# A change to a kernel

A Trainium2 kernel in Tile for eight cores. Each change is traced through the code before it is run; then its result is given, and at the end why.

## The inputs

The reference program's inputs, by name, type and shape, before any split over the cores:

~~~text
x: bfloat16 [2708, 128]
adj: bfloat16 [2708, 2708]
L0_gnn_Wq: bfloat16 [128, 128]
L0_gnn_bq: bfloat16 [128]
L0_gnn_Wk: bfloat16 [128, 128]
L0_gnn_bk: bfloat16 [128]
L0_gnn_Wv: bfloat16 [128, 128]
L0_gnn_bv: bfloat16 [128]
L0_gnn_Ws: bfloat16 [128, 128]
L0_gnn_bs: bfloat16 [128]
L0_gnn_Wb: bfloat16 [384, 1]
L1_gnn_msg_w: bfloat16 [128, 256]
L1_gnn_msg_b: bfloat16 [128]
L1_gnn_upd_w: bfloat16 [128, 256]
L1_gnn_upd_b: bfloat16 [128]
L1_gnn_ln_w: bfloat16 [128]
L1_gnn_ln_b: bfloat16 [128]
~~~

## The kernel

This version passes the check below. Parts that the changes do not touch are left out, as marked.

~~~python
import numpy as np
import ml_dtypes
from concourse import mybir
import concourse.bass as bass
N = 2708
D = 128
NP = 8
R = 113
CS = 341
NT = NP * CS
NB = 11
G = NT // NB
GP = CS // NB
TT = 13
NPS = 5
SL = TT * 128
KT = [(0, 5), (5, 9), (9, 13)]
GRP = [([0], 0, 5, 636), ([1, 2], 5, 13, 1020)]
BIG = -1e30
CAP = 2000.0
MAGIC = 1.5 * 2.0 ** 23
Alu = mybir.AluOpType
Act = mybir.ActivationFunctionType
AX = mybir.AxisListType
F32 = mybir.dt.float32
F16 = mybir.dt.float16
BF = mybir.dt.bfloat16
I32 = mybir.dt.int32
U32 = mybir.dt.uint32
U16 = mybir.dt.uint16
def input_shard_spec():
    return {}
def _consts():
# ... lines 34 to 44 left out
    f32[:, 0:88] = np.tile((np.arange(NB) != 0).astype(np.float32), 8)[None, :]
# ... lines 46 to 49 left out
    f32[:, 115:203] = np.tile(np.arange(NB, dtype=np.int32), 8)[None, :].view(np.float32)
    ids = np.arange(8, dtype=np.float32).reshape(8, 1)
    return b16.astype(ml_dtypes.bfloat16), f32, ids
def pieces(a, b):
    return [(o, min(512, b - o)) for o in range(a, b, 512)]
def kernel(tc, ins, outs):
    nc = tc.nc
    V, S, P, PE, SY = nc.vector, nc.scalar, nc.gpsimd, nc.tensor, nc.sync
    out = outs[0]
    x, adj = ins["x"], ins["adj"]
    cb, cf, cid = _consts()
    db, df, did = (nc.inline_tensor(a, name=n) for a, n in ((cb, "cb"), (cf, "cf"), (cid, "cid")))
    with tc.sbuf_pool(name="w", bufs=1) as w, tc.sbuf_pool(name="wk", bufs=2) as wk, \
            tc.psum_pool(name="ps", bufs=1) as ps:
        def psum(tag, shape, dt=F32, bufs=1):
            return ps.tile(shape, dt, name=tag, tag=tag, bufs=bufs)
        bc = w.tile([128, 776], BF, name="bc")
        fc = w.tile([128, 204], F32, name="fc")
        xs = w.tile([128, 3, 1024], BF, name="xs")
        adjt = [w.tile([128, NT], BF, name=f"adjt{t}") for t in range(3)]
        xo = w.tile([128, 3, D], BF, name="xo")
        S.dma_start(out=bc[:], in_=db[:, :])
# ... lines 72 to 87 left out
        Wq = w.tile([128, 2, D], BF, name="Wqs")
        Wk = w.tile([128, D], BF, name="Wk")
        Wv = w.tile([128, D], BF, name="Wv")
        brow = w.tile([1, 5, D], BF, name="brow")
# ... lines 92 to 96 left out
        bkc16 = w.tile([128, 1], BF, name="bkc16")
# ... lines 98 to 100 left out
        Wb3 = w.tile([128, 3, D], BF, name="Wb3")
        SY.dma_start(out=Wb3[:], in_=ins["L0_gnn_Wb"][:, :].rearrange("(k f) o -> (o k) f", k=3).partition_broadcast(128))
        mw = w.tile([128, 256], BF, name="mw")
        uw = w.tile([128, 256], BF, name="uw")
# ... lines 105 to 108 left out
        lnw = w.tile([128, 2, D], BF, name="lnw")
        SY.dma_start(out=lnw[:, 0, :], in_=ins["L1_gnn_ln_w"][:].partition_broadcast(128))
        SY.dma_start(out=lnw[:, 1, :], in_=ins["L1_gnn_ln_b"][:].partition_broadcast(128))
        pidc = w.tile([128, 1], F32, name="pidc")
        SY.dma_start(out=pidc[:], in_=did[bass.DynSlice(pid, 1), :].rearrange("a b -> (a b)").partition_broadcast(128))
        ident = bc[:, 0:128]
        tri = bc[:, 128:256]
        tri1 = bc[:, 256:384]
        bow = bc[:, 384:512]
# ... lines 118 to 125 left out
        dum = w.tile([128, 512], BF, name="dum")
        V.memset(dum[:], 0.0)
        sm = ps.tile([128, 512], F32, name="sm")
        pk = ps.tile([128, 512], F32, name="pk")
        pk2 = ps.tile([128, 512], F32, name="pk2")
        pdum = psum("pf", [128, 512], F32, NPS)
        for _ in range(13):
# ... lines 133 to 136 left out
        capt = w.tile([128, G], F16, name="capt")
        V.memset(capt[:], CAP - 40.0)
        magic = w.tile([128, 2], F32, name="magic")
        V.memset(magic[:, 0:1], MAGIC)
        V.memset(magic[:, 1:2], -MAGIC)
        onesb = w.tile([1, 128], BF, name="onesb")
        V.memset(onesb[:], 1.0)
        iE0 = w.tile([128, 640], F16, name="iE0")
        P.iota(iE0[:], [[1, 640]], base=0, channel_multiplier=0, allow_small_or_imprecise_dtypes=True)
        iE = w.tile([128, 640], F16, name="iE")
        V.tensor_scalar(iE[:], iE0[:], 0.5, None, Alu.add)
        xT = w.tile([128, NP, CS], BF, name="xT")
        P.memset(xT[:, :, 339:341], 0.0)
        xe = w.tile([128, SL, 1], BF, name="xe")
        for (_, k0, k1, gn) in GRP:
            P.memset(xe[:, k0 * 128 + gn:k1 * 128, :], 0.0)
        mhalf = w.tile([128, 1], F32, name="mhalf")
        P.memset(mhalf[:], -0.5)
        epsc = w.tile([128, 1], F32, name="epsc")
        P.memset(epsc[:], 1e-5)
        x1oT = w.tile([128, CS], BF, name="x1oT")
        P.memset(x1oT[:, 339:341], 0.0)
        x1c = w.tile([128, 3, 128], BF, name="x1c")
        P.memset(x1c[:, :, R:128], 0.0)
        st = [w.tile([128, 648], BF, name=f"st{t}") for t in range(3)]
        for t in range(3):
            E = (KT[t][1] - KT[t][0]) * 128
            P.memset(st[t][:, E:E + 1], 1.0)
        wsb = [w.tile([128, G + 1], F16, name=f"wsb{t}") for t in range(3)]
        R2 = [w.tile([128, G + 1], F16, name=f"R2{t}") for t in range(3)]
# ... lines 167 to 169 left out
        sid = w.tile([128, NB + 1, 128], F16, name="sid")
# ... lines 171 to 173 left out
        halfr = w.tile([1, 128 + G], F16, name="halfr")
        P.memset(halfr[0:1, 0:128], -1023.5)
        P.memset(halfr[0:1, 128:128 + G], 1.0)
        R3 = w.tile([128, 3, 2], F16, name="R3")
        idf = w.tile([128, 64], F32, name="idf")
        V.tensor_copy(idf[:], ident[:, 0:64])
        def warm(n):
            pd = psum("pf", [128, 512], F32, NPS)
            for _ in range(n):
                PE.matmul(pd[:], dum[:, 0:128], dum[:], start=True, stop=True)
        def table(q0):
            pt = psum("pf", [128, 2, 512], BF, NPS)
            for q in range(2):
                for ct in range(3):
                    n = 128 if ct < 2 else 83
                    PE.transpose(pt[:, q, ct * 128:ct * 128 + n], xs[0:n, ct, (q0 + q) * 128:(q0 + q + 1) * 128],
                                 ident[0:n, 0:n])
            (S.copy if q0 < 4 else V.tensor_copy)(xT[:, q0:q0 + 2, 0:339], pt[:, :, 0:339])
        ST = w.tile([128, SL], F16, name="ST")
        Sm = w.tile([128, TT, 128], BF, name="Sm")
        idxw = w.tile([128, TT * 8], U16, name="idxw")
        Gs = w.tile([128, TT], F32, name="Gs")
        V2 = w.tile([128, TT], F32, name="V2")
        bs = w.tile([128, TT], F32, name="bs")
        ro = w.tile([128, TT, 2], F32, name="ro")
        tot = w.tile([128, 3], F16, name="tot")
        offs = w.tile([128, 3, 3], F32, name="offs")
        R1 = [w.tile([128, 512], F16, name=f"R1{t}") for t in range(3)]
        mask = [w.tile([128, NT], BF, name=f"mask{t}") for t in range(3)]
        def pkv(t):
            return pk2[:, 0:G] if t == 2 else pk[:, t * 256:t * 256 + G]
        clt = [w.tile([128, 640], F16, name=f"cl{t}") for t in range(3)]
        def masks(t):
            V.tensor_scalar(mask[t][0:R, :], adjt[t][0:R, :], 0.0, None, Alu.not_equal)
        def words(t, a=0, b=NB + 2):
            mv = mask[t][0:R, :].rearrange("p (c q) -> p q c", q=8)
            for i in range(a, b):
                if i == 0:
                    PE.matmul(pkv(t), halfr[0:1, 0:128], halfr[0:1, 128:128 + G], start=True, stop=False)
                else:
                    PE.matmul(pkv(t), sid[0:R, i - 1, :], mv[:, :, (i - 1) % NB::NB], start=False, stop=(i == NB + 1))
        def counts(t):
            mf = wk.tile([128, G], F32, name="mf")
            S.activation(mf[:], pkv(t), Act.Identity, bias=magic[:, 0:1], scale=1.0 / 2048)
            with nc.allow_low_precision(reason="counts are integers, exact up to the slot capacity"):
                S.activation(R2[t][:, 1:G + 1], mf[:], Act.Identity, bias=magic[:, 1:2], accum_out=tot[:, t:t + 1])
            P.tensor_scalar(offs[:, t, 2:3], tot[:, t:t + 1], 0.5, None, Alu.mult)
        def prefix(t):
            PE.matmul(sm[:, 2 * t:2 * t + 1], tri, tot[:, t:t + 1], start=True, stop=True)
            PE.matmul(sm[:, 2 * t + 1:2 * t + 2], tri1, tot[:, t:t + 1], start=True, stop=True)
            V.tensor_scalar(offs[:, t, 0:2], sm[:, 2 * t:2 * t + 2], CAP, -CAP, Alu.min, Alu.max)
            P.tensor_copy(R1[t][:, 0:1], offs[:, t, 0:1])
            P.tensor_copy(R3[:, t, 1:2], offs[:, t, 0:1])
        def dist(t):
            k0, k1 = KT[t]
            E = (k1 - k0) * 128
            cl = clt[t]
            S.activation(cl[:, 0:E], iE[:, 0:E], Act.Abs, bias=offs[:, t, 1:2])
        def select(t):
            k0, k1 = KT[t]
            E = (k1 - k0) * 128
            V.tensor_tensor_scan(R1[t][:, 1:G], capt[:, 0:G - 1], R2[t][:, 1:G], offs[:, t, 0:1], Alu.min, Alu.add)
            V.tensor_scalar(ST[:, k0 * 128:k1 * 128], clt[t][:, 0:E], offs[:, t, 2:3], None, Alu.is_lt)
        def starts(t):
            E = (KT[t][1] - KT[t][0]) * 128
            P.tensor_scalar(st[t][:, 0:E], iE0[:, 0:E], offs[:, t, 0:1], None, Alu.is_equal)
        def diffs(t):
            V.scalar_tensor_tensor(wsb[t][:, 1:G + 1], pkv(t), 1.0 / 2048, R2[t][:, 1:G + 1], Alu.mult, Alu.subtract)
            V.tensor_tensor(R1[t][:, G:2 * G], wsb[t][:, 1:G + 1], wsb[t][:, 0:G], Alu.subtract)
        def fetch(t, a, b):
            for k in range(a, b):
                lh = ST[:, k * 128:(k + 1) * 128]
                pf = psum("pf", [128, 512], F32, NPS)
                PE.matmul(pf[:, 0:2 * G], lh, R1[t][:, 0:2 * G], start=True, stop=False)
                PE.matmul(pf[:, G:2 * G], lh, R2[t][:, 0:G], start=False, stop=True)
                sg = wk.tile([128, G], BF, name="sg", bufs=3)
                S.activation(sg[:], pf[:, 0:G], Act.Sign, bias=ebias[:, k:k + 1], scale=-1.0,
                             accum_out=Gs[:, k:k + 1])
                jk = wk.tile([128, G], BF, name="jk")
                V.scalar_tensor_tensor(jk[:], sg[:], 1.0, pf[:, G:2 * G], Alu.add, Alu.mult,
                                       accum_out=V2[:, k:k + 1])
        def rowof(t):
            k0, k1 = KT[t]
            for k in range(k0, k1):
                PE.matmul(sm[:, 8 + 2 * k:10 + 2 * k], ST[:, k * 128:(k + 1) * 128], R3[:, t, :], start=True, stop=True)
            V.tensor_copy(ro[:, k0:k1, :], sm[:, 8 + 2 * k0:8 + 2 * k1].rearrange("p (t c) -> p t c", c=2))
        def decode(grp):
            tiles, k0, k1, gn = grp
            T = k1 - k0
            sl = slice(k0, k1)
            Vi = wk.tile([128, 8], I32, name="Vi")
            V.tensor_scalar(Vi[:, 0:T], V2[:, sl], 1024.0, 1023.5, Alu.mult, Alu.add)
            kin = wk.tile([128, 8], F32, name="kin")
            V.tensor_tensor(kin[:, 0:T], ecol[:, sl], ro[:, sl, 1], Alu.subtract)
            yield
            cx = wk.tile([128, 8], I32, name="cx")
            V.tensor_scalar(cx[:, 0:T], Vi[:, 0:T], 11, None, Alu.arith_shift_right)
            bits = wk.tile([128, 8, NB], I32, name="bits")
            V.tensor_tensor(bits[:, 0:T, :], Vi[:, 0:T].unsqueeze(2).to_broadcast([128, T, NB]),
                            shf[:, 0:T, :], Alu.logical_shift_right)
            yield
            V.tensor_scalar(bits[:, 0:T, :], bits[:, 0:T, :], 1, None, Alu.bitwise_and)
            V.tensor_tensor(kin[:, 0:T], kin[:, 0:T], cx[:, 0:T], Alu.subtract)
            yield
            cb_ = wk.tile([128, 8, NB], F32, name="cb_")
            V.tensor_tensor_scan(cb_[:, 0:T, :].rearrange("p t b -> p (t b)"), nfirst[:, 0:T * NB],
                                 bits[:, 0:T, :].rearrange("p t b -> p (t b)"), 0.0, Alu.mult, Alu.add)
            yield
            V.tensor_tensor(cb_[:, 0:T, :], cb_[:, 0:T, :], kin[:, 0:T].unsqueeze(2).to_broadcast([128, T, NB]),
                            Alu.is_le)
            yield
            V.tensor_reduce(bs[:, sl], cb_[:, 0:T, :], AX.X, Alu.add)
            yield
            jf = wk.tile([128, 8], F16, name="jf")
            V.scalar_tensor_tensor(jf[:, 0:T], Gs[:, sl], NB * 0.5, bs[:, sl], Alu.mult, Alu.add)
            yield
            rw = wk.tile([128, 8, 8], F16, name="rw")
            V.tensor_tensor(rw[:, 0:T, :], jf[:, 0:T].unsqueeze(2).to_broadcast([128, T, 8]),
                            blk.unsqueeze(1).to_broadcast([128, T, 8]), Alu.mult)
            yield
            pw = sm[:, 40 + k0 * 8:40 + k1 * 8]
            PE.matmul(pw[:, 0:T * 8], wrapm, rw[:, 0:T, :].rearrange("p t q -> p (t q)"), start=True, stop=True)
            V.tensor_scalar(idxw[:, k0 * 8:k1 * 8], pw[:, 0:T * 8], float(NB * (G - 2) // 2), float(NT - 1),
                            Alu.add, Alu.min)
        def gather(grp, table):
            tiles, k0, k1, gn = grp
            P.indirect_copy(xe[:, k0 * 128:k0 * 128 + gn, :], table[:].rearrange("p q (c o) -> p (q c) o", o=1),
                            idxw[:, k0 * 8:k1 * 8], True)
        P.tensor_copy(R3[:, :, 0], rid.to_broadcast([128, 3]))
        Qs = w.tile([128, SL], F16, name="Qs")
        xoT = w.tile([128, 3, 128], BF, name="xoT")
        qs = w.tile([128, 3, D], F16, name="qs")
        xr = w.tile([128, 3, D], F32, name="xr")
        wT = w.tile([128, 4, D], BF, name="wT")
        def own():
            pt = psum("pf", [128, 1024], BF, NPS)
            for t in range(3):
                PE.transpose(pt[:, t * 128:(t + 1) * 128], xo[:, t, :], ident)
            S.copy(xoT[:].rearrange("p t f -> p (t f)"), pt[:, 0:384])
        def queries():
            for a, dst in ((0, qs), (1, xr)):
                pq = psum("pf", [128, 4, 128], F32, NPS)
                PE.matmul(pq[:, 0:3, :], onesb[:], brow[0:1, a:a + 1, :].to_broadcast([1, 3, D]), start=True, stop=False)
                for t in range(3):
                    PE.matmul(pq[:, t, :], xoT[:, t, :], Wq[:, a, :], start=False, stop=(t == 2))
                S.copy(dst[:], pq[:, 0:3, :])
        def weights():
            pt = psum("pf", [128, 1024], BF, NPS)
            for k in range(4):
                src = (mw if k < 2 else uw)[:, (k % 2) * 128:(k % 2) * 128 + 128]
                PE.transpose(pt[:, k * 128:(k + 1) * 128], src, ident)
            S.copy(wT[:].rearrange("p t f -> p (t f)"), pt[:, 0:512])
        Qs = w.tile([128, SL], F16, name="Qs")
        def qedge(grp):
            tiles, k0, k1, gn = grp
            for t in tiles:
                a, b = KT[t]
                for (o, n) in pieces(a * 128, b * 128):
                    pq = psum("pf", [128, 512], F32, NPS)
                    PE.matmul(pq[:, 0:n], qs[:, t, :], ST[:, o:o + n], start=True, stop=True)
                    S.copy(Qs[:, o:o + n], pq[:, 0:n])
        brkA = w.tile([8, 640], F32, name="brkA")
        brkB = w.tile([64, 512], F32, name="brkB")
        def breaks(grp):
            tiles, k0, k1, gn = grp
            M, E, brk = (8, 640, brkA) if len(tiles) == 1 else (64, 512, brkB)
            for (o, n) in pieces(0, E):
                pb = psum("pf", [128, 512], F32, NPS)
                for i, t in enumerate(tiles):
                    lo = E - o - n + 1
                    PE.matmul(pb[0:M, 0:n], mkw[:, 64 - 32 * i:64 - 32 * i + M], st[t][:, o:o + n],
                              start=(i == 0), stop=False)
                    PE.matmul(pb[0:M, 0:n], mkw[:, 60 - 32 * i:60 - 32 * i + M], st[t][:, lo:lo + n][:, ::-1],
                              start=False, stop=(i == len(tiles) - 1))
                S.copy(brk[:, o:o + n], pb[0:M, 0:n])
        def onehot(grp):
            tiles, k0, k1, gn = grp
            for k in range(k0, k1):
                V.tensor_scalar(Sm[:, k, :], iE0[:, 1:129], ro[:, k, 0:1], None, Alu.is_equal)
        ET = mybir.EngineType
        with tc.manual_schedule(engines={ET.PE, ET.DVE, ET.Activation, ET.Pool}):
# ... lines 355 to 375 left out
            fetch(0, 2, 3)
# ... lines 377 to 382 left out
            for q0 in range(0, NP, 2):
                table(q0)
            dA = decode(GRP[0])
            next(dA)
            for k in range(5, 9):
                fetch(1, k, k + 1)
                next(dA)
            rowof(1)
            for k in range(9, 12):
                fetch(2, k, k + 1)
                next(dA)
            for _ in dA:
                pass
            gather(GRP[0], xT)
            fetch(2, 12, 13)
            rowof(2)
            for _ in decode(GRP[1]):
                pass
            gather(GRP[1], xT)
        own()
        queries()
        starts(0)
        starts(1)
        starts(2)
        bkc = w.tile([128, 1], F32, name="bkc")
        P.tensor_copy(bkc[:], bkc16[:])
        qedge(GRP[0])
        breaks(GRP[0])
        onehot(GRP[0])
        weights()
        qedge(GRP[1])
        breaks(GRP[1])
        onehot(GRP[1])
        nw13 = w.tile([128, D], F32, name="nw13")
        w23 = w.tile([128, D], F32, name="w23")
        nzx = w.tile([128, 3], F32, name="nzx")
        P.tensor_tensor(nw13[:], Wb3[:, 0, :], Wb3[:, 2, :], Alu.add)
        P.tensor_scalar(nw13[:], nw13[:], -1.0, None, Alu.mult)
        P.tensor_tensor(w23[:], Wb3[:, 2, :], Wb3[:, 1, :], Alu.subtract)
        jk2 = w.tile([128, 3, D], F32, name="jk2")
        for t in range(3):
            V.scalar_tensor_tensor(jk2[:, t, :], xr[:, t, :], 1.0, w23[:], Alu.mult, Alu.mult, accum_out=nzx[:, t:t + 1])
        x1 = w.tile([128, 3, D], F32, name="x1")
        x1b = w.tile([128, 3, D], BF, name="x1b")
        SC = float(1.0 / np.sqrt(32.0))
        mv0 = w.tile([128, 3, 2], F32, name="mv0")
        rs0 = w.tile([128, 3], F32, name="rs0")
        def layer0(grp):
            tiles, k0, k1, gn = grp
            nt, T = len(tiles), k1 - k0
            s0, s1 = k0 * 128, k1 * 128
            TK = T // nt
            M, E, brk = (8, 640, brkA) if nt == 1 else (64, 512, brkB)
            xeT = xe[:].rearrange("p e o -> p (e o)")
            pr = wk.tile([128, 1024], BF, name="pr")
            for (o, n) in pieces(s0, s1):
                pkk = psum("pf", [128, 512], F32, NPS)
                PE.matmul(pkk[:, 0:n], Wk[:], xeT[:, o:o + n], start=True, stop=True)
                V.scalar_tensor_tensor(pr[:, o - s0:o - s0 + n], pkk[:, 0:n], bkc[:], Qs[:, o:o + n],
                                       Alu.add, Alu.mult)
            fb = wk.tile([64, 640], F32, name="fb")
            prev = BIG
            for (o, n) in pieces(0, E):
                pl = psum("pf", [128, 512], F32, NPS)
                for i, t in enumerate(tiles):
                    pi = pr[:, i * 512:i * 512 + E]
                    lo = E - o - n
                    PE.matmul(pl[0:M, 0:n], bow[:, 64 - 32 * i:64 - 32 * i + M], pi[:, o:o + n],
                              start=(i == 0), stop=False)
                    PE.matmul(pl[0:M, 0:n], bow[:, 60 - 32 * i:60 - 32 * i + M], pi[:, lo:lo + n][:, ::-1],
                              start=False, stop=(i == nt - 1))
                V.tensor_tensor_scan(fb[0:M, o:o + n], brk[:, o:o + n], pl[0:M, 0:n], prev, Alu.add, Alu.max)
                prev = fb[0:M, o + n - 1:o + n]
            ple = sm[:, 160 + 4 * k0:160 + 4 * k1]
            for k in range(T):
                PE.matmul(ple[:, 4 * k:4 * k + 4], pr[:, k * 128:(k + 1) * 128], bow[:, 64:68], start=True, stop=True)
            ls = wk.tile([128, 8, 4], F32, name="ls")
            S.copy(ls[:, 0:T, :], ple[:, 0:4 * T].rearrange("p (t h) -> p t h", h=4))
            fr = wk.tile([64, 640], F32, name="fr")
            S.copy(fr[0:M, 0:E], fb[0:M, 0:E][:, ::-1])
            pm = psum("pf", [128, 512], F32, NPS)
            pmv = pm[:, 0:TK * 2 * M].rearrange("p (t a c) -> p t a c", a=2, c=M)
            for k in range(TK):
                PE.transpose(pmv[:, k, 0, :], fb[0:M, k * 128:(k + 1) * 128], idf[0:M, 0:M])
            for k in range(TK):
                PE.transpose(pmv[:, k, 1, :], fr[0:M, k * 128:(k + 1) * 128], idf[0:M, 0:M])
            d1 = wk.tile([128, 8, 4], F32, name="d1")
            for i in range(nt):
                sl = slice(i * TK, (i + 1) * TK)
                V.tensor_tensor(d1[:, sl, :], ls[:, sl, :], pmv[:, :, 0, 32 * i:32 * i + 4], Alu.subtract)
            for i in range(nt):
                sl = slice(i * TK, (i + 1) * TK)
                V.tensor_tensor(ls[:, sl, :], ls[:, sl, :], pmv[:, :, 1, 32 * i + 4:32 * i + 8], Alu.subtract)
            V.tensor_tensor(d1[:, 0:T, :], d1[:, 0:T, :], ls[:, 0:T, :], Alu.min)
            pv = wk.tile([128, 8, 132], BF, name="pv")
            S.activation(pv[:, 0:T, 128:132], d1[:, 0:T, :], Act.Exp, scale=SC)
            for (o, n) in pieces(0, T * 128):
                pvp = psum("pf", [128, 512], F32, NPS)
                a, nk = o // 128, n // 128
                PE.matmul(pvp[:, 0:n].rearrange("p (t f) -> p t f", f=128), onesb[:],
                          brow[0:1, 2:3, :].to_broadcast([1, nk, D]), start=True, stop=False)
                for k in range(a, a + nk):
                    PE.matmul(pvp[:, (k - a) * 128:(k - a + 1) * 128], xeT[:, s0 + k * 128:s0 + (k + 1) * 128], Wv[:],
                              start=False, stop=(k == a + nk - 1))
                V.tensor_tensor(pv[:, a:a + nk, 0:128].rearrange("p t (h c) -> p t h c", h=4),
                                pvp[:, 0:n].rearrange("p (t h c) -> p t h c", h=4, c=32),
                                pv[:, a:a + nk, 128:132].unsqueeze(3).to_broadcast([128, nk, 4, 32]), Alu.mult)
            pa = pk
            for i, t in enumerate(tiles):
                a, b = KT[t]
                for k in range(a, b):
                    PE.matmul(pa[:, i * 132:i * 132 + 132], Sm[:, k, :], pv[:, k - k0, :], start=(k == a), stop=(k == b - 1))
            t0 = tiles[0]
            ts = slice(t0, t0 + nt)
            pav = pa[:, 0:nt * 132].rearrange("p (t f) -> p t f", f=132)
            den = wk.tile([128, 2, 4], F32, name="den")
            V.tensor_scalar(den[:, 0:nt, :], pav[:, :, 128:132], 1e-30, None, Alu.max)
            V.reciprocal(den[:, 0:nt, :], den[:, 0:nt, :])
            ob = wk.tile([128, 2, D], F32, name="ob")
            z = wk.tile([128, 2], F32, name="z")
            for i in range(nt):
                V.tensor_tensor(ob[:, i, :].rearrange("p (c h) -> p h c", h=4),
                                pav[:, i, 0:128].rearrange("p (h c) -> p h c", h=4),
                                den[:, i, :].unsqueeze(2).to_broadcast([128, 4, 32]), Alu.mult)
            jk = wk.tile([128, 2, D], F32, name="jk3")
            for i in range(nt):
                V.scalar_tensor_tensor(jk[:, i, :], ob[:, i, :], 1.0, nw13[:], Alu.mult, Alu.mult, accum_out=z[:, i:i + 1])
            V.tensor_tensor(z[:, 0:nt], z[:, 0:nt], nzx[:, ts], Alu.add)
            V.tensor_scalar(z[:, 0:nt], z[:, 0:nt], 80.0, None, Alu.min)
            S.activation(z[:, 0:nt], z[:, 0:nt], Act.Exp)
            y = wk.tile([128, 2, D], F32, name="y")
            V.tensor_tensor(y[:, 0:nt, :], xr[:, ts, :], ob[:, 0:nt, :], Alu.subtract)
            V.tensor_tensor(ob[:, 0:nt, :], ob[:, 0:nt, :], xo[:, ts, :], Alu.add)
            V.tensor_scalar(z[:, 0:nt], z[:, 0:nt], 1.0, None, Alu.add)
            V.reciprocal(z[:, 0:nt], z[:, 0:nt])
            for i in range(nt):
                V.scalar_tensor_tensor(y[:, i, :], y[:, i, :], z[:, i:i + 1], ob[:, i, :], Alu.mult, Alu.add)
            st6 = wk.tile([128, 2, 6], F32, name="st6")
            for i in range(nt):
                V.bn_stats(st6[:, i, :], y[:, i, :])
            for i in range(nt):
                V.bn_aggr(mv0[:, t0 + i, :], st6[:, i, :])
            S.activation(rs0[:, ts], mv0[:, ts, 1], Act.Ln, bias=epsc[:])
            S.activation(rs0[:, ts], rs0[:, ts], Act.Exp, scale=-0.5)
            for i, t in enumerate(tiles):
                V.tensor_scalar(x1b[:, t, :], y[:, i, :], mv0[:, t, 0:1], rs0[:, t:t + 1], Alu.subtract, Alu.mult)
            pt = psum("pf", [128, 1024], BF, NPS)
            for i, t in enumerate(tiles):
                PE.transpose(pt[:, i * 128:(i + 1) * 128], x1b[:, t, :], ident)
            S.copy(x1oT[:, 0:339].rearrange("p (r t) -> p t r", t=3)[:, ts, :],
                   pt[:, 0:nt * 128].rearrange("p (t r) -> p t r", r=128)[:, :, 0:R])
            for i, t in enumerate(tiles):
                V.tensor_scalar(x1[:, t, :], y[:, i, :], mv0[:, t, 0:1], rs0[:, t:t + 1], Alu.subtract, Alu.mult)
        layer0(GRP[0])
        layer0(GRP[1])
        x1T = w.tile([128, NP, CS], BF, name="x1T")
        with tc.collective(replica_groups=[list(range(8))], shared_outs=[x1T[:]], sems=1) as cc:
            (recv,) = cc.sems
            cc.remote_dma_broadcast_einops(x1T[:], x1oT[:], remote_sem=recv, repeat="R p f -> S p R f")
            cc.wait_inc(recv, 16, acquire=[x1T[:]])
        gi = w.tile([128, TT], I32, name="gi")
        V.tensor_scalar(gi[:], Gs[:], 0.5, float(G // 2 - 1), Alu.mult, Alu.add)
        pj = w.tile([128, TT], I32, name="pj")
        V.tensor_scalar(pj[:], gi[:], 1058.0, None, Alu.mult)
        V.tensor_scalar(pj[:], pj[:], 15, None, Alu.arith_shift_right)
        cj = w.tile([128, TT], F32, name="cj")
        V.scalar_tensor_tensor(cj[:], pj[:], -float(GP), gi[:], Alu.mult, Alu.add)
        V.scalar_tensor_tensor(cj[:], cj[:], float(NB), bs[:], Alu.mult, Alu.add)
        V.scalar_tensor_tensor(cj[:], cj[:], 8.0, pj[:], Alu.mult, Alu.add)
        V.tensor_scalar(cj[:], cj[:], float(N - 1), None, Alu.min)
        ir = w.tile([128, TT], F32, name="ir")
        V.tensor_scalar(ir[:], ro[:, :, 0], 24.0, pidc[:], Alu.mult, Alu.add)
        for t in range(3):
            a, b = KT[t]
            V.tensor_scalar(ir[:, a:b], ir[:, a:b], float(8 * t - 24), 0.0, Alu.add, Alu.max)
        V.tensor_scalar(ir[:], ir[:], float(N - 1), None, Alu.min)
        fi = w.tile([128, TT], U32, name="fi")
        V.scalar_tensor_tensor(fi[:], ir[:], float(N), cj[:], Alu.mult, Alu.add)
        ae = w.tile([128, TT], BF, name="ae")
        for k in range(TT):
            P.indirect_dma_start(out=ae[:, k:k + 1], out_offset=None,
                                 in_=adj[:, :].rearrange("a b -> (a b)").rearrange("(a o) -> a o", o=1),
                                 in_offset=bass.IndirectOffsetOnAxis(ap=fi[:, k:k + 1], axis=0))
        Sa = w.tile([128, TT, 128], BF, name="Sa")
        aef = w.tile([128, TT], F32, name="aef")
        for (_, k0, k1, gn) in GRP:
            V.tensor_copy(aef[:, k0:k1], ae[:, k0:k1])
            for k in range(k0, k1):
                V.tensor_scalar(Sa[:, k, :], Sm[:, k, :], aef[:, k:k + 1], None, Alu.mult)
        ss = w.tile([128, 3, D], F16, name="ss")
        yo = w.tile([128, 3, D], BF, name="yo")
        x1p = w.tile([128, 3, D], F32, name="x1p")
        V.tensor_copy(x1c[:, :, 0:R], x1oT[:, 0:339].rearrange("p (r t) -> p t r", t=3))
        pmb = psum("pf", [128, 512], F32, NPS)
        for t in range(3):
            PE.matmul(pmb[:, t * 128:(t + 1) * 128], x1c[:, t, :], wT[:, 0, :], start=True, stop=False)
            PE.matmul(pmb[:, t * 128:(t + 1) * 128], onesb[:], brow[0:1, 3, :], start=False, stop=True)
        S.copy(ss[:].rearrange("p t f -> p (t f)"), pmb[:, 0:384])
        V.tensor_tensor(x1p[:], x1[:], lnw[:, 1:2, :].to_broadcast([128, 3, D]), Alu.add)
        mv1 = w.tile([128, 3, 2, 2], F32, name="mv1")
        rs1 = w.tile([128, 3, 2], F32, name="rs1")
        def norm(src, i, t, c):
            st6 = wk.tile([128, 6], F32, name="st61")
            V.bn_stats(st6[:], src)
            V.bn_aggr(mv1[:, t, c, :], st6[:])
            tmp = wk.tile([128, 1], F32, name="ve")
            V.tensor_scalar(tmp[:], mv1[:, t, c, 1:2], 1e-5, None, Alu.add)
            P.tensor_tensor(rs1[:, t, c:c + 1], tmp[:], mhalf[:], Alu.pow)
        def layer1(grp):
            tiles, k0, k1, gn = grp
            nt, T = len(tiles), k1 - k0
            s0, s1 = k0 * 128, k1 * 128
            xeT = xe[:].rearrange("p e o -> p (e o)")
            g = wk.tile([128, 8, D], BF, name="g")
            for t in tiles:
                for (o, n) in pieces(KT[t][0] * 128, KT[t][1] * 128):
                    ph = psum("pf", [128, 512], F32, NPS)
                    for k in range(o // 128, (o + n) // 128):
                        c = slice(k * 128, (k + 1) * 128)
# ... lines 602 to 605 left out
            for i, t in enumerate(tiles):
# ... lines 607 to 610 left out
                ag = wk.tile([128, 128], BF, name="ag")
# ... lines 612 to 616 left out
                h = wk.tile([128, D], F32, name="h")
# ... lines 618 to 628 left out
        ev = w.tile([R, 3, NP, D], BF, name="ev")
# ... lines 630 to 638 left out
~~~

## The check

Each version is built for the chip and then run in the instruction-level simulator with its race detector on. The run must end, and the outputs must be finite and agree with the reference within bounds. A version can fail by a data race, a semaphore race, a deadlock, NaN or inf, wrong values, a read of memory that it has not written, or a refusal by the build. The simulator fills memory that was never written with NaN and refuses most reads of bytes that still belong to an earlier tile. Tile gives a tile its slot at its first write; tiles of one tag take their slots in the order in which the code first writes them, while other ready work may be reordered; a deadlock over slots is found when the kernel is built.

## Change 1, to the kernel above

~~~diff
--- before.py
+++ after.py
@@ -350,6 +350,168 @@
             tiles, k0, k1, gn = grp
             for k in range(k0, k1):
                 V.tensor_scalar(Sm[:, k, :], iE0[:, 1:129], ro[:, k, 0:1], None, Alu.is_equal)
+        bkc = w.tile([128, 1], F32, name="bkc")
+        P.tensor_copy(bkc[:], bkc16[:])
+        nw13 = w.tile([128, D], F32, name="nw13")
+        w23 = w.tile([128, D], F32, name="w23")
+        nzx = w.tile([128, 3], F32, name="nzx")
+        P.tensor_tensor(nw13[:], Wb3[:, 0, :], Wb3[:, 2, :], Alu.add)
+        P.tensor_scalar(nw13[:], nw13[:], -1.0, None, Alu.mult)
+        P.tensor_tensor(w23[:], Wb3[:, 2, :], Wb3[:, 1, :], Alu.subtract)
+        jk2 = w.tile([128, 3, D], F32, name="jk2")
+        def xrdot():
+            for t in range(3):
+                V.scalar_tensor_tensor(jk2[:, t, :], xr[:, t, :], 1.0, w23[:], Alu.mult, Alu.mult, accum_out=nzx[:, t:t + 1])
+        x1 = w.tile([128, 3, D], F32, name="x1")
+        x1b = w.tile([128, 3, D], BF, name="x1b")
+        SC = float(1.0 / np.sqrt(32.0))
+        mv0 = w.tile([128, 3, 2], F32, name="mv0")
+        rs0 = w.tile([128, 3], F32, name="rs0")
+        def layer0(grp):
+            tiles, k0, k1, gn = grp
+            nt, T = len(tiles), k1 - k0
+            s0, s1 = k0 * 128, k1 * 128
+            TK = T // nt
+            M, E, brk = (8, 640, brkA) if nt == 1 else (64, 512, brkB)
+            xeT = xe[:].rearrange("p e o -> p (e o)")
+            pr = wk.tile([128, 1024], BF, name="pr")
+            for (o, n) in pieces(s0, s1):
+                pkk = psum("pf", [128, 512], F32, NPS)
+                PE.matmul(pkk[:, 0:n], Wk[:], xeT[:, o:o + n], start=True, stop=True)
+                V.scalar_tensor_tensor(pr[:, o - s0:o - s0 + n], pkk[:, 0:n], bkc[:], Qs[:, o:o + n],
+                                       Alu.add, Alu.mult)
+            yield
+            fb = wk.tile([64, 640], F32, name="fb")
+            prev = BIG
+            for (o, n) in pieces(0, E):
+                pl = psum("pf", [128, 512], F32, NPS)
+                for i, t in enumerate(tiles):
+                    pi = pr[:, i * 512:i * 512 + E]
+                    lo = E - o - n
+                    PE.matmul(pl[0:M, 0:n], bow[:, 64 - 32 * i:64 - 32 * i + M], pi[:, o:o + n],
+                              start=(i == 0), stop=False)
+                    PE.matmul(pl[0:M, 0:n], bow[:, 60 - 32 * i:60 - 32 * i + M], pi[:, lo:lo + n][:, ::-1],
+                              start=False, stop=(i == nt - 1))
+                V.tensor_tensor_scan(fb[0:M, o:o + n], brk[:, o:o + n], pl[0:M, 0:n], prev, Alu.add, Alu.max)
+                prev = fb[0:M, o + n - 1:o + n]
+            yield
+            ple = sm[:, 160 + 4 * k0:160 + 4 * k1]
+            for k in range(T):
+                PE.matmul(ple[:, 4 * k:4 * k + 4], pr[:, k * 128:(k + 1) * 128], bow[:, 64:68], start=True, stop=True)
+            ls = wk.tile([128, 8, 4], F32, name="ls")
+            S.copy(ls[:, 0:T, :], ple[:, 0:4 * T].rearrange("p (t h) -> p t h", h=4))
+            fr = wk.tile([64, 640], F32, name="fr")
+            S.copy(fr[0:M, 0:E], fb[0:M, 0:E][:, ::-1])
+            pm = psum("pf", [128, 512], F32, NPS)
+            pmv = pm[:, 0:TK * 2 * M].rearrange("p (t a c) -> p t a c", a=2, c=M)
+            for k in range(TK):
+                PE.transpose(pmv[:, k, 0, :], fb[0:M, k * 128:(k + 1) * 128], idf[0:M, 0:M])
+            for k in range(TK):
+                PE.transpose(pmv[:, k, 1, :], fr[0:M, k * 128:(k + 1) * 128], idf[0:M, 0:M])
+            d1 = wk.tile([128, 8, 4], F32, name="d1")
+            for i in range(nt):
+                sl = slice(i * TK, (i + 1) * TK)
+                V.tensor_tensor(d1[:, sl, :], ls[:, sl, :], pmv[:, :, 0, 32 * i:32 * i + 4], Alu.subtract)
+            for i in range(nt):
+                sl = slice(i * TK, (i + 1) * TK)
+                V.tensor_tensor(ls[:, sl, :], ls[:, sl, :], pmv[:, :, 1, 32 * i + 4:32 * i + 8], Alu.subtract)
+            V.tensor_tensor(d1[:, 0:T, :], d1[:, 0:T, :], ls[:, 0:T, :], Alu.min)
+            pv = wk.tile([128, 8, 132], BF, name="pv")
+            S.activation(pv[:, 0:T, 128:132], d1[:, 0:T, :], Act.Exp, scale=SC)
+            yield
+            for (o, n) in pieces(0, T * 128):
+                pvp = psum("pf", [128, 512], F32, NPS)
+                a, nk = o // 128, n // 128
+                PE.matmul(pvp[:, 0:n].rearrange("p (t f) -> p t f", f=128), onesb[:],
+                          brow[0:1, 2:3, :].to_broadcast([1, nk, D]), start=True, stop=False)
+                for k in range(a, a + nk):
+                    PE.matmul(pvp[:, (k - a) * 128:(k - a + 1) * 128], xeT[:, s0 + k * 128:s0 + (k + 1) * 128], Wv[:],
+                              start=False, stop=(k == a + nk - 1))
+                V.tensor_tensor(pv[:, a:a + nk, 0:128].rearrange("p t (h c) -> p t h c", h=4),
+                                pvp[:, 0:n].rearrange("p (t h c) -> p t h c", h=4, c=32),
+                                pv[:, a:a + nk, 128:132].unsqueeze(3).to_broadcast([128, nk, 4, 32]), Alu.mult)
+            yield
+            pa = pk
+            for i, t in enumerate(tiles):
+                a, b = KT[t]
+                for k in range(a, b):
+                    PE.matmul(pa[:, i * 132:i * 132 + 132], Sm[:, k, :], pv[:, k - k0, :], start=(k == a), stop=(k == b - 1))
+            t0 = tiles[0]
+            ts = slice(t0, t0 + nt)
+            pav = pa[:, 0:nt * 132].rearrange("p (t f) -> p t f", f=132)
+            den = wk.tile([128, 2, 4], F32, name="den")
+            V.tensor_scalar(den[:, 0:nt, :], pav[:, :, 128:132], 1e-30, None, Alu.max)
+            V.reciprocal(den[:, 0:nt, :], den[:, 0:nt, :])
+            ob = wk.tile([128, 2, D], F32, name="ob")
+            z = wk.tile([128, 2], F32, name="z")
+            for i in range(nt):
+                V.tensor_tensor(ob[:, i, :].rearrange("p (c h) -> p h c", h=4),
+                                pav[:, i, 0:128].rearrange("p (h c) -> p h c", h=4),
+                                den[:, i, :].unsqueeze(2).to_broadcast([128, 4, 32]), Alu.mult)
+            jk = wk.tile([128, 2, D], F32, name="jk3")
+            for i in range(nt):
+                V.scalar_tensor_tensor(jk[:, i, :], ob[:, i, :], 1.0, nw13[:], Alu.mult, Alu.mult, accum_out=z[:, i:i + 1])
+            V.tensor_tensor(z[:, 0:nt], z[:, 0:nt], nzx[:, ts], Alu.add)
+            V.tensor_scalar(z[:, 0:nt], z[:, 0:nt], 80.0, None, Alu.min)
+            S.activation(z[:, 0:nt], z[:, 0:nt], Act.Exp)
+            yield
+            y = wk.tile([128, 2, D], F32, name="y")
+            V.tensor_tensor(y[:, 0:nt, :], xr[:, ts, :], ob[:, 0:nt, :], Alu.subtract)
+            V.tensor_tensor(ob[:, 0:nt, :], ob[:, 0:nt, :], xo[:, ts, :], Alu.add)
+            V.tensor_scalar(z[:, 0:nt], z[:, 0:nt], 1.0, None, Alu.add)
+            V.reciprocal(z[:, 0:nt], z[:, 0:nt])
+            for i in range(nt):
+                V.scalar_tensor_tensor(y[:, i, :], y[:, i, :], z[:, i:i + 1], ob[:, i, :], Alu.mult, Alu.add)
+            st6 = wk.tile([128, 2, 6], F32, name="st6")
+            for i in range(nt):
+                V.bn_stats(st6[:, i, :], y[:, i, :])
+            for i in range(nt):
+                V.bn_aggr(mv0[:, t0 + i, :], st6[:, i, :])
+            S.activation(rs0[:, ts], mv0[:, ts, 1], Act.Ln, bias=epsc[:])
+            S.activation(rs0[:, ts], rs0[:, ts], Act.Exp, scale=-0.5)
+            yield
+            for i, t in enumerate(tiles):
+                V.tensor_scalar(x1b[:, t, :], y[:, i, :], mv0[:, t, 0:1], rs0[:, t:t + 1], Alu.subtract, Alu.mult)
+            pt = psum("pf", [128, 1024], BF, NPS)
+            for i, t in enumerate(tiles):
+                PE.transpose(pt[:, i * 128:(i + 1) * 128], x1b[:, t, :], ident)
+            S.copy(x1oT[:, 0:339].rearrange("p (r t) -> p t r", t=3)[:, ts, :],
+                   pt[:, 0:nt * 128].rearrange("p (t r) -> p t r", r=128)[:, :, 0:R])
+            yield
+            for i, t in enumerate(tiles):
+                V.tensor_scalar(x1[:, t, :], y[:, i, :], mv0[:, t, 0:1], rs0[:, t:t + 1], Alu.subtract, Alu.mult)
+        fi = w.tile([128, TT], U32, name="fi")
+        def edgepos():
+            gi = w.tile([128, TT], I32, name="gi")
+            V.tensor_scalar(gi[:], Gs[:], 0.5, float(G // 2 - 1), Alu.mult, Alu.add)
+            pj = w.tile([128, TT], I32, name="pj")
+            V.tensor_scalar(pj[:], gi[:], 1058.0, None, Alu.mult)
+            V.tensor_scalar(pj[:], pj[:], 15, None, Alu.arith_shift_right)
+            cj = w.tile([128, TT], F32, name="cj")
+            V.scalar_tensor_tensor(cj[:], pj[:], -float(GP), gi[:], Alu.mult, Alu.add)
+            V.scalar_tensor_tensor(cj[:], cj[:], float(NB), bs[:], Alu.mult, Alu.add)
+            V.scalar_tensor_tensor(cj[:], cj[:], 8.0, pj[:], Alu.mult, Alu.add)
+            V.tensor_scalar(cj[:], cj[:], float(N - 1), None, Alu.min)
+            ir = w.tile([128, TT], F32, name="ir")
+            V.tensor_scalar(ir[:], ro[:, :, 0], 24.0, pidc[:], Alu.mult, Alu.add)
+            for t in range(3):
+                a, b = KT[t]
+                V.tensor_scalar(ir[:, a:b], ir[:, a:b], float(8 * t - 24), 0.0, Alu.add, Alu.max)
+            V.tensor_scalar(ir[:], ir[:], float(N - 1), None, Alu.min)
+            V.scalar_tensor_tensor(fi[:], ir[:], float(N), cj[:], Alu.mult, Alu.add)
+        ae = w.tile([128, TT], BF, name="ae")
+        def indirect():
+            for k in range(TT):
+                P.indirect_dma_start(out=ae[:, k:k + 1], out_offset=None,
+                                     in_=adj[:, :].rearrange("a b -> (a b)").rearrange("(a o) -> a o", o=1),
+                                     in_offset=bass.IndirectOffsetOnAxis(ap=fi[:, k:k + 1], axis=0))
+        Sa = w.tile([128, TT, 128], BF, name="Sa")
+        aef = w.tile([128, TT], F32, name="aef")
+        def wsum():
+            for (_, k0, k1, gn) in GRP:
+                V.tensor_copy(aef[:, k0:k1], ae[:, k0:k1])
+                for k in range(k0, k1):
+                    V.tensor_scalar(Sa[:, k, :], Sm[:, k, :], aef[:, k:k + 1], None, Alu.mult)
         ET = mybir.EngineType
         with tc.manual_schedule(engines={ET.PE, ET.DVE, ET.Activation, ET.Pool}):
             masks(0)
@@ -373,6 +535,9 @@
             fetch(0, 0, 2)
             counts(2)
             prefix(2)
+            starts(0)
+            starts(1)
+            starts(2)
             fetch(0, 2, 3)
             dist(2)
             diffs(2)
@@ -396,179 +561,47 @@
             gather(GRP[0], xT)
             fetch(2, 12, 13)
             rowof(2)
+            own()
+            queries()
+            qedge(GRP[0])
             for _ in decode(GRP[1]):
                 pass
             gather(GRP[1], xT)
-        own()
-        queries()
-        starts(0)
-        starts(1)
-        starts(2)
-        bkc = w.tile([128, 1], F32, name="bkc")
-        P.tensor_copy(bkc[:], bkc16[:])
-        qedge(GRP[0])
-        breaks(GRP[0])
-        onehot(GRP[0])
-        weights()
-        qedge(GRP[1])
-        breaks(GRP[1])
-        onehot(GRP[1])
-        nw13 = w.tile([128, D], F32, name="nw13")
-        w23 = w.tile([128, D], F32, name="w23")
-        nzx = w.tile([128, 3], F32, name="nzx")
-        P.tensor_tensor(nw13[:], Wb3[:, 0, :], Wb3[:, 2, :], Alu.add)
-        P.tensor_scalar(nw13[:], nw13[:], -1.0, None, Alu.mult)
-        P.tensor_tensor(w23[:], Wb3[:, 2, :], Wb3[:, 1, :], Alu.subtract)
-        jk2 = w.tile([128, 3, D], F32, name="jk2")
-        for t in range(3):
-            V.scalar_tensor_tensor(jk2[:, t, :], xr[:, t, :], 1.0, w23[:], Alu.mult, Alu.mult, accum_out=nzx[:, t:t + 1])
-        x1 = w.tile([128, 3, D], F32, name="x1")
-        x1b = w.tile([128, 3, D], BF, name="x1b")
-        SC = float(1.0 / np.sqrt(32.0))
-        mv0 = w.tile([128, 3, 2], F32, name="mv0")
-        rs0 = w.tile([128, 3], F32, name="rs0")
-        def layer0(grp):
-            tiles, k0, k1, gn = grp
-            nt, T = len(tiles), k1 - k0
-            s0, s1 = k0 * 128, k1 * 128
-            TK = T // nt
-            M, E, brk = (8, 640, brkA) if nt == 1 else (64, 512, brkB)
-            xeT = xe[:].rearrange("p e o -> p (e o)")
-            pr = wk.tile([128, 1024], BF, name="pr")
-            for (o, n) in pieces(s0, s1):
-                pkk = psum("pf", [128, 512], F32, NPS)
-                PE.matmul(pkk[:, 0:n], Wk[:], xeT[:, o:o + n], start=True, stop=True)
-                V.scalar_tensor_tensor(pr[:, o - s0:o - s0 + n], pkk[:, 0:n], bkc[:], Qs[:, o:o + n],
-                                       Alu.add, Alu.mult)
-            fb = wk.tile([64, 640], F32, name="fb")
-            prev = BIG
-            for (o, n) in pieces(0, E):
-                pl = psum("pf", [128, 512], F32, NPS)
-                for i, t in enumerate(tiles):
-                    pi = pr[:, i * 512:i * 512 + E]
-                    lo = E - o - n
-                    PE.matmul(pl[0:M, 0:n], bow[:, 64 - 32 * i:64 - 32 * i + M], pi[:, o:o + n],
-                              start=(i == 0), stop=False)
-                    PE.matmul(pl[0:M, 0:n], bow[:, 60 - 32 * i:60 - 32 * i + M], pi[:, lo:lo + n][:, ::-1],
-                              start=False, stop=(i == nt - 1))
-                V.tensor_tensor_scan(fb[0:M, o:o + n], brk[:, o:o + n], pl[0:M, 0:n], prev, Alu.add, Alu.max)
-                prev = fb[0:M, o + n - 1:o + n]
-            ple = sm[:, 160 + 4 * k0:160 + 4 * k1]
-            for k in range(T):
-                PE.matmul(ple[:, 4 * k:4 * k + 4], pr[:, k * 128:(k + 1) * 128], bow[:, 64:68], start=True, stop=True)
-            ls = wk.tile([128, 8, 4], F32, name="ls")
-            S.copy(ls[:, 0:T, :], ple[:, 0:4 * T].rearrange("p (t h) -> p t h", h=4))
-            fr = wk.tile([64, 640], F32, name="fr")
-            S.copy(fr[0:M, 0:E], fb[0:M, 0:E][:, ::-1])
-            pm = psum("pf", [128, 512], F32, NPS)
-            pmv = pm[:, 0:TK * 2 * M].rearrange("p (t a c) -> p t a c", a=2, c=M)
-            for k in range(TK):
-                PE.transpose(pmv[:, k, 0, :], fb[0:M, k * 128:(k + 1) * 128], idf[0:M, 0:M])
-            for k in range(TK):
-                PE.transpose(pmv[:, k, 1, :], fr[0:M, k * 128:(k + 1) * 128], idf[0:M, 0:M])
-            d1 = wk.tile([128, 8, 4], F32, name="d1")
-            for i in range(nt):
-                sl = slice(i * TK, (i + 1) * TK)
-                V.tensor_tensor(d1[:, sl, :], ls[:, sl, :], pmv[:, :, 0, 32 * i:32 * i + 4], Alu.subtract)
-            for i in range(nt):
-                sl = slice(i * TK, (i + 1) * TK)
-                V.tensor_tensor(ls[:, sl, :], ls[:, sl, :], pmv[:, :, 1, 32 * i + 4:32 * i + 8], Alu.subtract)
-            V.tensor_tensor(d1[:, 0:T, :], d1[:, 0:T, :], ls[:, 0:T, :], Alu.min)
-            pv = wk.tile([128, 8, 132], BF, name="pv")
-            S.activation(pv[:, 0:T, 128:132], d1[:, 0:T, :], Act.Exp, scale=SC)
-            for (o, n) in pieces(0, T * 128):
-                pvp = psum("pf", [128, 512], F32, NPS)
-                a, nk = o // 128, n // 128
-                PE.matmul(pvp[:, 0:n].rearrange("p (t f) -> p t f", f=128), onesb[:],
-                          brow[0:1, 2:3, :].to_broadcast([1, nk, D]), start=True, stop=False)
-                for k in range(a, a + nk):
-                    PE.matmul(pvp[:, (k - a) * 128:(k - a + 1) * 128], xeT[:, s0 + k * 128:s0 + (k + 1) * 128], Wv[:],
-                              start=False, stop=(k == a + nk - 1))
-                V.tensor_tensor(pv[:, a:a + nk, 0:128].rearrange("p t (h c) -> p t h c", h=4),
-                                pvp[:, 0:n].rearrange("p (t h c) -> p t h c", h=4, c=32),
-                                pv[:, a:a + nk, 128:132].unsqueeze(3).to_broadcast([128, nk, 4, 32]), Alu.mult)
-            pa = pk
-            for i, t in enumerate(tiles):
-                a, b = KT[t]
-                for k in range(a, b):
-                    PE.matmul(pa[:, i * 132:i * 132 + 132], Sm[:, k, :], pv[:, k - k0, :], start=(k == a), stop=(k == b - 1))
-            t0 = tiles[0]
-            ts = slice(t0, t0 + nt)
-            pav = pa[:, 0:nt * 132].rearrange("p (t f) -> p t f", f=132)
-            den = wk.tile([128, 2, 4], F32, name="den")
-            V.tensor_scalar(den[:, 0:nt, :], pav[:, :, 128:132], 1e-30, None, Alu.max)
-            V.reciprocal(den[:, 0:nt, :], den[:, 0:nt, :])
-            ob = wk.tile([128, 2, D], F32, name="ob")
-            z = wk.tile([128, 2], F32, name="z")
-            for i in range(nt):
-                V.tensor_tensor(ob[:, i, :].rearrange("p (c h) -> p h c", h=4),
-                                pav[:, i, 0:128].rearrange("p (h c) -> p h c", h=4),
-                                den[:, i, :].unsqueeze(2).to_broadcast([128, 4, 32]), Alu.mult)
-            jk = wk.tile([128, 2, D], F32, name="jk3")
-            for i in range(nt):
-                V.scalar_tensor_tensor(jk[:, i, :], ob[:, i, :], 1.0, nw13[:], Alu.mult, Alu.mult, accum_out=z[:, i:i + 1])
-            V.tensor_tensor(z[:, 0:nt], z[:, 0:nt], nzx[:, ts], Alu.add)
-            V.tensor_scalar(z[:, 0:nt], z[:, 0:nt], 80.0, None, Alu.min)
-            S.activation(z[:, 0:nt], z[:, 0:nt], Act.Exp)
-            y = wk.tile([128, 2, D], F32, name="y")
-            V.tensor_tensor(y[:, 0:nt, :], xr[:, ts, :], ob[:, 0:nt, :], Alu.subtract)
-            V.tensor_tensor(ob[:, 0:nt, :], ob[:, 0:nt, :], xo[:, ts, :], Alu.add)
-            V.tensor_scalar(z[:, 0:nt], z[:, 0:nt], 1.0, None, Alu.add)
-            V.reciprocal(z[:, 0:nt], z[:, 0:nt])
-            for i in range(nt):
-                V.scalar_tensor_tensor(y[:, i, :], y[:, i, :], z[:, i:i + 1], ob[:, i, :], Alu.mult, Alu.add)
-            st6 = wk.tile([128, 2, 6], F32, name="st6")
-            for i in range(nt):
-                V.bn_stats(st6[:, i, :], y[:, i, :])
-            for i in range(nt):
-                V.bn_aggr(mv0[:, t0 + i, :], st6[:, i, :])
-            S.activation(rs0[:, ts], mv0[:, ts, 1], Act.Ln, bias=epsc[:])
-            S.activation(rs0[:, ts], rs0[:, ts], Act.Exp, scale=-0.5)
-            for i, t in enumerate(tiles):
-                V.tensor_scalar(x1b[:, t, :], y[:, i, :], mv0[:, t, 0:1], rs0[:, t:t + 1], Alu.subtract, Alu.mult)
-            pt = psum("pf", [128, 1024], BF, NPS)
-            for i, t in enumerate(tiles):
-                PE.transpose(pt[:, i * 128:(i + 1) * 128], x1b[:, t, :], ident)
-            S.copy(x1oT[:, 0:339].rearrange("p (r t) -> p t r", t=3)[:, ts, :],
-                   pt[:, 0:nt * 128].rearrange("p (t r) -> p t r", r=128)[:, :, 0:R])
-            for i, t in enumerate(tiles):
-                V.tensor_scalar(x1[:, t, :], y[:, i, :], mv0[:, t, 0:1], rs0[:, t:t + 1], Alu.subtract, Alu.mult)
-        layer0(GRP[0])
-        layer0(GRP[1])
+            breaks(GRP[0])
+            edgepos()
+            indirect()
+            qedge(GRP[1])
+            breaks(GRP[1])
+            lA = layer0(GRP[0])
+            lB = layer0(GRP[1])
+            next(lA)
+            weights()
+            xrdot()
+            next(lA)
+            onehot(GRP[0])
+            next(lB)
+            next(lA)
+            next(lA)
+            next(lB)
+            onehot(GRP[1])
+            next(lA)
+            next(lB)
+            next(lA)
+            next(lB)
+            next(lA)
+            next(lB)
+            next(lB)
+            next(lB)
+            for _ in lA:
+                pass
+            for _ in lB:
+                pass
         x1T = w.tile([128, NP, CS], BF, name="x1T")
         with tc.collective(replica_groups=[list(range(8))], shared_outs=[x1T[:]], sems=1) as cc:
             (recv,) = cc.sems
             cc.remote_dma_broadcast_einops(x1T[:], x1oT[:], remote_sem=recv, repeat="R p f -> S p R f")
             cc.wait_inc(recv, 16, acquire=[x1T[:]])
-        gi = w.tile([128, TT], I32, name="gi")
-        V.tensor_scalar(gi[:], Gs[:], 0.5, float(G // 2 - 1), Alu.mult, Alu.add)
-        pj = w.tile([128, TT], I32, name="pj")
-        V.tensor_scalar(pj[:], gi[:], 1058.0, None, Alu.mult)
-        V.tensor_scalar(pj[:], pj[:], 15, None, Alu.arith_shift_right)
-        cj = w.tile([128, TT], F32, name="cj")
-        V.scalar_tensor_tensor(cj[:], pj[:], -float(GP), gi[:], Alu.mult, Alu.add)
-        V.scalar_tensor_tensor(cj[:], cj[:], float(NB), bs[:], Alu.mult, Alu.add)
-        V.scalar_tensor_tensor(cj[:], cj[:], 8.0, pj[:], Alu.mult, Alu.add)
-        V.tensor_scalar(cj[:], cj[:], float(N - 1), None, Alu.min)
-        ir = w.tile([128, TT], F32, name="ir")
-        V.tensor_scalar(ir[:], ro[:, :, 0], 24.0, pidc[:], Alu.mult, Alu.add)
-        for t in range(3):
-            a, b = KT[t]
-            V.tensor_scalar(ir[:, a:b], ir[:, a:b], float(8 * t - 24), 0.0, Alu.add, Alu.max)
-        V.tensor_scalar(ir[:], ir[:], float(N - 1), None, Alu.min)
-        fi = w.tile([128, TT], U32, name="fi")
-        V.scalar_tensor_tensor(fi[:], ir[:], float(N), cj[:], Alu.mult, Alu.add)
-        ae = w.tile([128, TT], BF, name="ae")
-        for k in range(TT):
-            P.indirect_dma_start(out=ae[:, k:k + 1], out_offset=None,
-                                 in_=adj[:, :].rearrange("a b -> (a b)").rearrange("(a o) -> a o", o=1),
-                                 in_offset=bass.IndirectOffsetOnAxis(ap=fi[:, k:k + 1], axis=0))
-        Sa = w.tile([128, TT, 128], BF, name="Sa")
-        aef = w.tile([128, TT], F32, name="aef")
-        for (_, k0, k1, gn) in GRP:
-            V.tensor_copy(aef[:, k0:k1], ae[:, k0:k1])
-            for k in range(k0, k1):
-                V.tensor_scalar(Sa[:, k, :], Sm[:, k, :], aef[:, k:k + 1], None, Alu.mult)
+        wsum()
         ss = w.tile([128, 3, D], F16, name="ss")
         yo = w.tile([128, 3, D], BF, name="yo")
         x1p = w.tile([128, 3, D], F32, name="x1p")
~~~

### Trace

1. The hunks, in order.
- Hunk 1 moves `bkc`, `nw13`, `w23`, `nzx`, `x1`, `mv0` and the like above `tc.manual_schedule`. It turns `layer0` into a generator with seven `yield` lines. It wraps other code as `xrdot`, `edgepos`, `indirect` and `wsum`. Pools touched: `w`, `wk` (bufs 2), PSUM tag `pf` (5 slots), banks `sm` and `pk`.
- Hunk 2 puts `starts(0..2)` after `prefix(2)`: Pool, `st[t]`, `iE0`, `offs`.
- Hunk 3 moves `own`, `queries` and `qedge(GRP[0])` before `decode(GRP[1])`. It puts `breaks`, `edgepos`, `indirect`, `onehot`, `weights`, `xrdot` and the interleaved `lA`/`lB` inside the manual block. The `aef` and `Sa` code after the collective becomes a call of `wsum()`.

2. New prelude: are the operands written before they are read? `P.tensor_copy(bkc[:], bkc16[:])` reads a tile from the opening section (its load is in left-out lines; its old reader stood later in the same program). `nw13` and `w23` read `Wb3`, loaded by the printed `SY.dma_start(out=Wb3[:], ...)`. All four Pool instructions read and write SBUF only. The in-place negation of `nw13` stays in each partition, so each Q7 core rereads only its own output; the cross-core hazard that the Trainium skill's GPSIMD engine page describes does not arise.

3. Do the generators run out? Segments are numbered by the `yield` that ends them: 1 `pr`, 2 `fb`, 3 `pv` exponent, 4 `pv` values, 5 `pa` to `z`, 6 `y` to `rs0`, 7 `x1oT`, with 8 being `x1`. The call order reads A1, weights, xrdot, A2, onehot 0, B1, A3, A4, B2, onehot 1, A5, B3, A6, B4, A7, B5, B6, B7, A8, B8. `lA` receives seven `next` calls and `lB` seven, against seven `yield` lines. No `StopIteration` escapes, and the two `for` loops run both tails.

4. Are producers ahead of consumers in that order? A1 reads `xe` columns 0 to 639, from `gather(GRP[0], xT)`, and `Qs[:, 0:640]`, from `qedge(GRP[0])`. A2 reads `brkA`, from `breaks(GRP[0])`. A5 reads `Sm` for k 0..4 (onehot 0) and `nzx` (`xrdot`); both precede. B1 reads `xe` columns 640 to 1663 and `Qs` there: `gather(GRP[1])` writes 640 to 1659, the earlier `P.memset` fills the last four, and `qedge(GRP[1])` precedes. B2 reads `brkB`. B5 reads `Sm` k 5..12, written by onehot 1 before A5. Every pair closes.

5. Does `w23` reach `xrdot` with `xr` ready? `xr` is written by `S.copy(dst[:], pq[:, 0:3, :])` in `queries()`, which now stands before `decode(GRP[1])`, and `xrdot()` comes after A1. The dependence is ScalarE to VectorE through a tile, and Tile puts the wait.

6. The shared bank `pk`: can `lB` overwrite sums that `lA` still needs? `pa = pk` in both. A5 writes columns 0:132 and its reads of `pav` (the `den` max and the `ob` product) are all inside segment 5; A6 to A8 name neither `pav` nor `pk`. B5 writes 0:264 after A5 in program order, so PE waits for VectorE's last `pav` read. Within B5, the `start` of the second group clears bits over the bank × quadrants (the Trainium skill's PSUM page), but the first group has had its last matmul by then. The former users, `pkv(0)` and `pkv(1)`, are read by `diffs` before `fetch` can use `R1`, well ahead of A5.

7. Bank `sm`: columns 0:6 prefix, 8:34 `rowof`, 40:144 `pw`, 160:212 `ple`. With k0 = 0, `ple` is 160:180; with k0 = 5, 180:212. Every matmul there has `start=True, stop=True`, so a cleared bit costs nothing. A3 and B3 follow the decodes in order. One tile covers the bank, so accesses by two engines are serialized.

8. Slots of `wk`. The tags `pr`, `fb`, `ls`, `fr`, `d1`, `pv`, `den`, `ob`, `z`, `jk3`, `y`, `st6` each get one tile from `lA` and one from `lB`: two tiles, two slots. Both are live at once, for instance `pr` from B1 while A3 reads A's `pr`; neither needs the other's slot. `decode` has tags of its own, and its two runs do not overlap. First-write order for each tag is A then B, as the segments run.

9. Slots of `pf`: can five deadlock? Every `pf` tile is filled and read inside one segment: `pkk` by the `pr` product, `pl` by the scan, `pm` by the `d1`/`ls` subtractions, `pvp` by the product, `pt` by `S.copy`. No `pf` tile spans a `yield`. The tile taking a slot waits on readers that stand earlier in the text on every manual engine, so no cycle can form among the in-order queues.

10. `starts(0..2)` after `prefix(2)`. It reads `offs[:, t, 0:1]`, written in `prefix(t)` by VectorE. `prefix(2)` stands directly above. `fetch(0, 0, 2)` needs `R1[0]`, whose column 0 and scan seed come from `prefix(0)`, so that precedes too. `prefix(1)` lies in left-out lines; the printed lines do not fix its place, though stages 0 and 2 are both in place at this point. `st[t]` column E was set to 1.0 before; columns 0:E are written whole. `breaks` then reads `lo = E - o - n + 1` up to E: for E 640 the pieces are (0, 512) with columns 129 to 640 and (512, 128) with 1 to 128. All are written.

11. `edgepos` and `indirect`. `Gs` is complete after `fetch(2, 12, 13)`, `bs` after both decodes, `ro` after `rowof(2)`. All thirteen columns are in place. `fi` is at most 2707·2708 + 2707 = 7333263, below 2^24, so exact in fp32 and within `adj`. Thirteen Pool DMAs then read `fi[:, k:k + 1]` behind `gather(GRP[1])`; each writes its own column of `ae`, and `wsum` reads `ae` later through Tile's wait.

12. Does the collective see all of `x1oT`? A7 writes the stride-3 columns of tile 0 and B7 those of tiles 1 and 2, in all 0:339; 339:341 are memset. Both stand before the broadcast. `x1T` is untouched until then. A8 and B8 fill `x1` before `x1p` reads it.

13. Space: the same tiles under the same names and shapes exist as before, so the totals do not grow. Operands keep their engines: Pool still has no PSUM operand in `starts`, and VectorE's `scalar_tensor_tensor` on `pkk` has a single PSUM input.

14. Weighing. The change reorders work whose bodies are unaltered. The riskiest new access is B5 writing `pk` close behind A5; it closes because the last `pav` read, the `ob` product, lies in segment 5, before B5. What remains open is the left-out position of `prefix(1)` and the indirect DMAs inside the manual block. No printed line leads to a failure, so a pass is forecast.

Verdict before the run: it passes the check (chance of passing: 85 in 100).

### Result

The version passed the check.

## Why change 1 passed

A near version read memory that it had not written, or went out of bounds:

~~~text
concourse.bass_interp.WorkerFailure: Worker process crashed during simulation: 1 (exit code 1), 2 (exit code 1), 3 (exit code 1), 4 (exit code 1), 5 (exit code 1), 6 (exit code 1), 7 (exit code 1), 8 (exit code 1)
Worker 1 raised RuntimeError: Attempt to read data for sbuf tensor st0_200 (id: 35) accessed memory that's uninitialized
(The other workers' errors are in this exception's `raised`, and on stderr.)
~~~

From that version to this one:

~~~diff
--- before.py
+++ after.py
@@ -536,4 +536,7 @@
             counts(2)
             prefix(2)
+            starts(0)
+            starts(1)
+            starts(2)
             fetch(0, 2, 3)
             dist(2)
~~~

The easiest place to break was `st`. The prelude writes only one column of each tile, `P.memset(st[t][:, E:E + 1], 1.0)`. Columns 0 to E-1 come solely from `starts(t)`, whose `P.tensor_scalar(st[t][:, 0:E], ...)` used to stand shortly before `breaks`, with the `bkc` copy and `qedge(GRP[0])` between. The change removes those calls from after the gathers and moves `breaks` into the manual block, where `PE.matmul(pb[0:M, 0:n], ..., st[t][:, o:o + n], ...)` reads 0:512 of `st[0]` first.

The three lines `starts(0)`, `starts(1)`, `starts(2)` after `prefix(2)` supply those bytes ahead of `breaks(GRP[0])`. The near version differs only by lacking them. Its message names tensor `st0_200` as read while uninitialized, which is tile `st0`; the reading instruction is not named, but the matmul in `breaks(GRP[0])` is likely, as the printed code has no other reader of `st`. The rule comes from the check: a version can fail by a read of memory that it has not written, as by this matmul.

`starts(t)` itself needs `offs[:, t, 0:1]`, written by `prefix(t)`; `prefix(2)` stands directly above. The rest holds because each generator segment's producers precede it, and the last read of `pav` lies before the fifth `yield`, ahead of `lB`'s write to `pk`.

On a chip. No chip run of this version is shown, and a pass in the simulator leaves that open.

The trace in hindsight. The forecast was right. Step 10 decided it: it found `starts` ahead of `breaks` and column E set by the memset. Step 14 ranked `pk` as riskiest; the near run shows the `st` write was the line at stake.

Step 4 is false in one detail: `gather(GRP[0], xT)` has `gn` 636, so it writes `xe` columns 0 to 635, and the earlier `P.memset` fills 636 to 639; all 640 are still written before A1. Step 9's "Every `pf` tile is filled and read inside one segment" holds for the `layer0` tiles that it lists; elsewhere `pdum` is a `pf` tile that no printed line reads. Step 6's "the first group has had its last matmul by then" checks: i = 0 ends with k = 8 before i = 1 starts.

Recounted, 2707·2708 + 2707 = 7333263 and the seven `next` calls on each generator hold.

Steps 2 and 10 rested on left-out lines, the `bkc16` load and `prefix(1)`; the pass settles both for the simulator, as it does the indirect DMAs in the manual block.

To carry over. When a change moves a reader such as `breaks` earlier and removes the calls that filled its tile, look for the new place of each writer and check that it covers every column read, since a memset of one column does not.
